# A change to a kernel

A Trainium2 kernel in Tile for eight cores. Each change is traced through the code before it is run; then its result is given, and at the end why.

## The reference

~~~python
import numpy as np
import jax
import jax.numpy as jnp
def _softmax(x, axis=-1):
    return jax.nn.softmax(x, axis=axis)
def _gelu(x):
    return jax.nn.gelu(x, approximate=True)
def _silu(x):
    return jax.nn.silu(x)
def _sigmoid(x):
    return jax.nn.sigmoid(x)
def _layernorm(x, axis=-1, eps=1e-05):
    m = jnp.mean(x, axis=axis, keepdims=True)
    v = jnp.var(x, axis=axis, keepdims=True)
    return (x - m) / jnp.sqrt(v + eps)
def _scatter_add(tgt, idx, src, axis=0):
    return tgt.at[idx].add(src)
def _segment_sum(src, seg, n):
    return jax.ops.segment_sum(src, seg, n)
kernel_name = 'mk_rec_standalone_d1_rec_r8_c248be'
def setup_float32(seed: int=0):
    np.random.seed(seed)
    _w = jnp.asarray
    def _rec_inputs():
        import jax
        import jax.numpy as jnp
        _rk = jax.random.key(0)
        r_feature = -0.0002422 + 0.999987 * jax.random.normal(jax.random.fold_in(_rk, 1), (512, 200, 64), jnp.float32)
        return r_feature
    r_feature = _rec_inputs()
    def _L0_rec_setup():
        import jax, jax.numpy as jnp
        import numpy as np
        B, F, E = (256, 200, 64)
        key = jax.random.key(0)
        k1, k2 = jax.random.split(key)
        feature = jax.random.normal(k1, (B, F, E), dtype=jnp.float32)
        weight = 0.01 * jax.random.normal(k2, (F, E, E), dtype=jnp.float32)
        return {'feature': feature, 'weight': weight}
    _L0_rec_all = _L0_rec_setup()
    _L0_rec_in = {k: v for k, v in _L0_rec_all.items() if k in ('weight',)}
    del _L0_rec_all
    return {'r_feature': r_feature, 'L0_rec_weight': _L0_rec_in['weight']}
def reference_float32(r_feature, L0_rec_weight):
    import jax
    import jax.numpy as jnp
    def _L0_rec_ref(feature, weight):
        import jax, jax.numpy as jnp
        import numpy as np
        B, F, E = (256, 200, 64)
        bilinear = jnp.einsum('bie,ied->bid', feature, weight)
        out = jnp.einsum('bid,bjd->bij', bilinear, feature)
        return out
    y = _L0_rec_ref(r_feature, L0_rec_weight)
    return y
_drawn_inputs = setup_float32
def setup_float32(seed=0):
    import zlib
    import numpy as np
    out = dict(_drawn_inputs(seed))
    spreads = {}
    factors = {}
    for name, (base, spread) in spreads.items():
        noise = np.random.default_rng([zlib.crc32(name.encode()), seed]).standard_normal(out[name].shape)
        drawn = base * np.exp(spread * noise) if base else spread * noise
        out[name] = jnp.asarray(drawn.astype(out[name].dtype))
    for name, factor in factors.items():
        out[name] = (out[name] * factor).astype(out[name].dtype)
    return out
def setup_inputs():
    return {k: jnp.asarray(v).astype(jnp.bfloat16) for k, v in setup_float32(0).items()}
def reference(**inputs):
    out = reference_float32(**{k: v.astype(jnp.float32) for k, v in inputs.items()})
    return jax.tree.map(lambda v: v.astype(jnp.bfloat16), out)
~~~

## The kernel

This version passes the check below.

~~~python
from concourse import mybir
import concourse.bass as bass
from concourse.masks import make_identity
BF = mybir.dt.bfloat16
F32 = mybir.dt.float32
I, E = 200, 64
GB = 32
U = 4
def input_shard_spec():
    return {}
def kernel(tc, ins, outs):
    nc = tc.nc
    f, w = ins["r_feature"], ins["L0_rec_weight"]
    out = outs[0]
    ng = 512 // GB
    with (
        tc.sbuf_pool(name="const", bufs=1) as cpool,
        tc.sbuf_pool(name="work", bufs=2) as pool,
        tc.sbuf_pool(name="stage", bufs=4) as spool,
        tc.psum_pool(name="pst", bufs=2) as pst,
        tc.psum_pool(name="psb", bufs=2) as psb,
        tc.psum_pool(name="psg", bufs=2) as psg,
    ):
        ident = cpool.tile([128, 128], BF, name="ident")
        make_identity(nc, ident[:])
        w2 = cpool.tile([128, 100, E], BF, name="w2")
        wv = w[:, :, :].rearrange("(i t) e d -> t e i d", t=2)
        for t in range(2):
            nc.sync.dma_start(out=w2[64 * t:64 * t + 64], in_=wv[t])
        eng = [nc.vector.tensor_copy, nc.scalar.copy]
        cnt = [0]
        def evac(o, i):
            eng[cnt[0] % 2](o, i)
            cnt[0] += 1
        for g in range(ng):
            fn = pool.tile([128, 50, E], BF, name="fn")
            nc.sync.dma_start(
                out=fn[:], in_=f[GB * g:GB * g + GB].rearrange("b (q r) e -> (b q) r e", q=4))
            ft = pool.tile([128, GB, 4, 25], BF, name="ft")
            for c in range(0, 25, 5):
                pt = pst.tile([128, 5, 128], BF, name="pt")
                for k in range(5):
                    nc.tensor.transpose(pt[:, k], fn[:, 2 * (c + k):2 * (c + k) + 2].rearrange("p t e -> p (t e)"), ident[:])
                evac(ft[:, :, :, c:c + 5], pt[:].rearrange("m k (b q) -> m b q k", q=4))
            ftf = ft[:].rearrange("m b q r -> m b (q r)")
            bt = pool.tile([128, GB, 2, 100], BF, name="bt")
            for c in range(0, 100, 16):
                n = min(16, 100 - c)
                pbs = [psb.tile([128, 16, GB], F32, name=f"pb{t}") for t in range(2)]
                for k in range(n):
                    for t in range(2):
                        s = slice(64 * t, 64 * t + 64)
                        for m in range(2):
                            nc.tensor.matmul(pbs[t][64 * m:64 * m + 64, k], lhsT=w2[s, c + k], rhs=ftf[s, :, c + k], start=True, stop=True)
                for t in range(2):
                    evac(bt[:, :, t, c:c + n], pbs[t][:, :n].rearrange("m p b -> m b p"))
            for u in range(0, GB, U):
                st = spool.tile([128, U, 2, 200], BF, name="st")
                for h in range(0, U, 2):
                    for t in range(2):
                        pg = psg.tile([128, 2, 2, 100], F32, name="pg")
                        s = slice(64 * t, 64 * t + 64)
                        for k in range(2):
                            b = u + h + k
                            for r in range(2):
                                nc.tensor.matmul(pg[:100, k, r], lhsT=bt[s, b, r], rhs=ftf[s, b], start=True, stop=True)
                        evac(st[:100, h:h + 2].rearrange("p b r (j t) -> p b r j t", t=2)[:, :, :, :, t], pg[:100])
                b0 = GB * g + u
                ov = out[b0:b0 + U].rearrange("b (p r) j -> p b (r j)", r=2)
                sv = st[:].rearrange("p b r j -> p b (r j)")
                nc.sync.dma_start(out=ov[:96], in_=sv[:96])
                nc.sync.dma_start(out=ov[96:], in_=sv[96:100])
~~~

## The check

Each version is built for the chip and then run in the instruction-level simulator with its race detector on. The run must end, and the outputs must be finite and agree with the reference within bounds. A version can fail by a data race, a semaphore race, a deadlock, NaN or inf, wrong values, a read of memory that it has not written, or a refusal by the build. The simulator fills memory that was never written with NaN and refuses most reads of bytes that still belong to an earlier tile. Tile gives a tile its slot at its first write; tiles of one tag take their slots in the order in which the code first writes them, while other ready work may be reordered; a deadlock over slots is found when the kernel is built. The race detector takes semaphore waits and drains, with what follows from them, as order. Queue order serves between TensorE's matmuls and transposes, except in the row-tile case below; on another engine it does not order a compute instruction's write after an earlier compute instruction's read, whatever the distance. It also counts as data races, when nothing orders them, two engines on one PSUM bank and 32-partition quadrant, reads included; two matmuls from different row tiles of one tiling mode into one bank and quadrant; and two Pool instructions in which different Q7 cores both read or both write the same 16 partitions, the cores being counted from each operand's start partition. A wait on an engine's compute instruction covers its earlier compute instructions. Most reads of SBUF or PSUM bytes last written under another tensor's name are refused, padding included.

## Change 1, to the kernel above

~~~diff
--- before.py
+++ after.py
@@ -1,72 +1,120 @@
 from concourse import mybir
-import concourse.bass as bass
+from concourse.libnrt import ArmIdentity, PhysicalAddress, get_dma_mask_from_physical
 from concourse.masks import make_identity
 BF = mybir.dt.bfloat16
 F32 = mybir.dt.float32
-I, E = 200, 64
+E = 64
+NB = 64
 GB = 32
 U = 4
+NU = NB // U
+S = 3
+NODE = 128
 def input_shard_spec():
-    return {}
+    return {"r_feature": (("core_a", "core_b", "hbm"), None, None)}
 def kernel(tc, ins, outs):
     nc = tc.nc
     f, w = ins["r_feature"], ins["L0_rec_weight"]
     out = outs[0]
-    ng = 512 // GB
+    phys_of = {ArmIdentity(k, n=NODE).logical: ArmIdentity(k, n=NODE).pa.phys for k in range(NODE)}
     with (
         tc.sbuf_pool(name="const", bufs=1) as cpool,
         tc.sbuf_pool(name="work", bufs=2) as pool,
-        tc.sbuf_pool(name="stage", bufs=4) as spool,
         tc.psum_pool(name="pst", bufs=2) as pst,
         tc.psum_pool(name="psb", bufs=2) as psb,
         tc.psum_pool(name="psg", bufs=2) as psg,
     ):
+        st = [cpool.tile([128, U, 2, 200], BF, name=f"st{k}") for k in range(NU)]
+        rcv = [[cpool.tile([128, U, 400], BF, name=f"rcv{r}_{s}") for s in range(S)] for r in range(7)]
+        fn = []
+        for g in range(2):
+            t = cpool.tile([128, 50, E], BF, name=f"fn{g}")
+            fn.append(t)
+        w2 = [cpool.tile([128, 25, E], BF, name=f"w2_{c}") for c in range(4)]
+        wv = w[:, :, :].rearrange("(c i t) e d -> c t e i d", t=2, c=4)
+        def load_f(g):
+            nc.sync.dma_start(
+                out=fn[g][:], in_=f[GB * g:GB * g + GB].rearrange("b (q r) e -> (b q) r e", q=4))
+        load_f(0)
+        for c in range(4):
+            for t in range(2):
+                nc.sync.dma_start(out=w2[c][64 * t:64 * t + 64], in_=wv[c, t])
+        load_f(1)
         ident = cpool.tile([128, 128], BF, name="ident")
         make_identity(nc, ident[:])
-        w2 = cpool.tile([128, 100, E], BF, name="w2")
-        wv = w[:, :, :].rearrange("(i t) e d -> t e i d", t=2)
-        for t in range(2):
-            nc.sync.dma_start(out=w2[64 * t:64 * t + 64], in_=wv[t])
         eng = [nc.vector.tensor_copy, nc.scalar.copy]
         cnt = [0]
         def evac(o, i):
             eng[cnt[0] % 2](o, i)
             cnt[0] += 1
-        for g in range(ng):
-            fn = pool.tile([128, 50, E], BF, name="fn")
-            nc.sync.dma_start(
-                out=fn[:], in_=f[GB * g:GB * g + GB].rearrange("b (q r) e -> (b q) r e", q=4))
+        for g in range(2):
             ft = pool.tile([128, GB, 4, 25], BF, name="ft")
             for c in range(0, 25, 5):
                 pt = pst.tile([128, 5, 128], BF, name="pt")
                 for k in range(5):
-                    nc.tensor.transpose(pt[:, k], fn[:, 2 * (c + k):2 * (c + k) + 2].rearrange("p t e -> p (t e)"), ident[:])
+                    src = fn[g][:, 2 * (c + k):2 * (c + k) + 2].rearrange("p t e -> p (t e)")
+                    nc.tensor.transpose(pt[:, k], src, ident[:])
                 evac(ft[:, :, :, c:c + 5], pt[:].rearrange("m k (b q) -> m b q k", q=4))
             ftf = ft[:].rearrange("m b q r -> m b (q r)")
             bt = pool.tile([128, GB, 2, 100], BF, name="bt")
-            for c in range(0, 100, 16):
-                n = min(16, 100 - c)
-                pbs = [psb.tile([128, 16, GB], F32, name=f"pb{t}") for t in range(2)]
-                for k in range(n):
+            for c in range(4):
+                for lo, n in ((0, 13), (13, 12)):
+                    pbs = [psb.tile([128, 13, GB], F32, name=f"pb{t}") for t in range(2)]
+                    for k in range(n):
+                        for t in range(2):
+                            s = slice(64 * t, 64 * t + 64)
+                            for m in range(2):
+                                nc.tensor.matmul(pbs[t][64 * m:64 * m + 64, k], lhsT=w2[c][s, lo + k],
+                                                 rhs=ftf[s, :, 25 * c + lo + k], start=True, stop=True)
                     for t in range(2):
-                        s = slice(64 * t, 64 * t + 64)
-                        for m in range(2):
-                            nc.tensor.matmul(pbs[t][64 * m:64 * m + 64, k], lhsT=w2[s, c + k], rhs=ftf[s, :, c + k], start=True, stop=True)
-                for t in range(2):
-                    evac(bt[:, :, t, c:c + n], pbs[t][:, :n].rearrange("m p b -> m b p"))
-            for u in range(0, GB, U):
-                st = spool.tile([128, U, 2, 200], BF, name="st")
+                        evac(bt[:, :, t, 25 * c + lo:25 * c + lo + n], pbs[t][:, :n].rearrange("m p b -> m b p"))
+            for u in range(GB // U):
+                sv = st[g * (GB // U) + u]
                 for h in range(0, U, 2):
                     for t in range(2):
                         pg = psg.tile([128, 2, 2, 100], F32, name="pg")
                         s = slice(64 * t, 64 * t + 64)
                         for k in range(2):
-                            b = u + h + k
+                            b = u * U + h + k
                             for r in range(2):
                                 nc.tensor.matmul(pg[:100, k, r], lhsT=bt[s, b, r], rhs=ftf[s, b], start=True, stop=True)
-                        evac(st[:100, h:h + 2].rearrange("p b r (j t) -> p b r j t", t=2)[:, :, :, :, t], pg[:100])
-                b0 = GB * g + u
-                ov = out[b0:b0 + U].rearrange("b (p r) j -> p b (r j)", r=2)
-                sv = st[:].rearrange("p b r j -> p b (r j)")
-                nc.sync.dma_start(out=ov[:96], in_=sv[:96])
-                nc.sync.dma_start(out=ov[96:], in_=sv[96:100])
+                        evac(sv[:100, h:h + 2].rearrange("p b r (j t) -> p b r j t", t=2)[:, :, :, :, t], pg[:100])
+        def store(b0, src):
+            ov = out[b0:b0 + U].rearrange("b (p r) j -> p b (r j)", r=2)
+            nc.sync.dma_start(out=ov[:96], in_=src[:96])
+            nc.sync.dma_start(out=ov[96:], in_=src[96:100])
+        mine = [t[:].rearrange("p b r j -> p b (r j)") for t in st]
+        shared = [t[:] for row in rcv for t in row]
+        with tc.collective(replica_groups=[list(range(8))], shared_outs=shared, sems=8 * S) as cc:
+            credit = cc.sems[7 * S:]
+            for arm in tc.SwitchCoreId([mybir.EngineType.Pool, mybir.EngineType.SP], n=NODE):
+                rank = arm.logical % 8
+                base = arm.logical - rank
+                if rank == 0:
+                    cc.wait_entry_barrier(synchronizes=[])
+                    for k in range(NU // 2):
+                        store(U * k, mine[k])
+                    for k in range(NU):
+                        for r in range(7):
+                            slot = rcv[r][k % S]
+                            src = phys_of[base + 1 + r]
+                            m = bin(get_dma_mask_from_physical(src, arm.pa.phys)).count("1")
+                            cc.wait_inc(cc.sems[r * S + k % S], m, acquire=[slot[:]])
+                            store(NB * (r + 1) + U * k, slot[:])
+                            if k + S < NU:
+                                pa = PhysicalAddress.from_phys(src)
+                                back = get_dma_mask_from_physical(arm.pa.phys, src)
+                                cc.remote_sem_update(credit[k % S], pid=pa.pnc, routing_id=pa.rid,
+                                                     dma_engine_mask=back & -back, release=[slot[:]])
+                        if k < NU // 2:
+                            store(U * (NU // 2 + k), mine[NU // 2 + k])
+                else:
+                    dst = phys_of[base]
+                    pa = PhysicalAddress.from_phys(dst)
+                    for k in range(NU):
+                        slot = rcv[rank - 1][k % S]
+                        if k >= S:
+                            cc.wait_inc(credit[k % S], 1, acquire_for_writing=[slot[:]], block_collective=True)
+                        cc.remote_dma(slot[:100], mine[k][:100], remote_sem=cc.sems[(rank - 1) * S + k % S],
+                                      pid=pa.pnc, routing_id=pa.rid,
+                                      dma_engine_mask=get_dma_mask_from_physical(arm.pa.phys, dst))
~~~

### Trace

1. The hunks in order.
- Imports: `bass` is replaced by `ArmIdentity`, `PhysicalAddress` and `get_dma_mask_from_physical`.
- Constants: `NB=64`, `NU=16`, `S=3`, `NODE=128`.
- `input_shard_spec` splits `r_feature` on axis 0, leaving 64 of 512 rows per core.
- Pools: the `stage` pool goes. Sixteen `st`, twenty-one `rcv`, two `fn` and four `w2_` tiles join `const`.
- Loads: `w` is loaded in four chunks between `load_f(0)` and `load_f(1)`.
- Compute: two groups instead of sixteen, with `pb` chunks of 13 and 12 pairs.
- Output: cores 1 to 7 send each `st` to rank 0 over 21 arrival and 3 credit semaphores; rank 0 stores all 512 rows.

2. Does SBUF hold it? Bytes per partition: `st` 16 × 3200 = 51200; `rcv` 21 × 3200 = 67200; `fn` 2 × 6400 = 12800; `w2_` 4 × 3200 = 12800; `ident` 256; `ft` 2 × 6400 = 12800; `bt` 2 × 12800 = 25600. The sum is 182656. The Trainium skill's SBUF page leaves about 208 KiB, so about 30,000 bytes remain. This counts each distinct `name=` as its own slot in `const`, as `pb{t}` does in the earlier code. PSUM: `pt` 1280 bytes × 2, `pb0` and `pb1` 13 × 32 × 4 = 1664 × 2 each, `pg` 1600 × 2. Each fits one 2 KiB bank, eight banks in all.

3. Do the weight chunks match the features? `"(c i t) e d -> c t e i d"` with c=4, t=2 gives i=25 and feature 50c+2i+t. For c=0, lo=0, k=0 the matmul takes `w2[0][s, 0]` and `ftf[s, :, 0]`. For c=2, lo=13, k=4 it takes `w2[2][s, 17]` and column 67, feature 134+t. For c=3, lo=13, k=11 it takes index 24 and column 99. `ftf` column q·25+r comes from `fn` feature 50q+2r+t, because partition (b q) holds fifty features. The two sides agree. The evacuation writes `bt` columns 25c+lo to 25c+lo+n, covering 0–12, 13–24, … 88–99 without a gap.

4. Are there PSUM conflicts? t=0 and t=1 are row tiles 0 and 64. They write separate tiles `pbs[0]` and `pbs[1]`, hence separate banks. `m` selects partitions 0–63 or 64–127 within one row tile, which queue order covers. `pg` is a new tile for every t, and reuse waits for its evacuation. The last chunk has n=12 and `[:, :n]` reads only written columns.

5. Do the `st` tiles get every byte that is read? For g=0, u=0, `sv = st[0]` and b = 0…3; for g=1, u=7, `sv = st[15]` and b = 28…31. Both h values and both t parities fill `[:100]`, all 4 × 2 × 200 elements. Readers are `src[:96]`, `src[96:100]` and `mine[k][:100]`, so partitions 100–127 are never read. No `st` is overwritten later, so no reader delays a writer. The one-slot `const` tags therefore never need a release.

6. Operands of the transfer: `slot[:100]` is [100, 4, 400] and `mine[k][:100]`, after `"p b r j -> p b (r j)"`, has the same shape. Rank 0 reads `slot` on 0–99 only, bytes the remote write supplied under that name. `ov` is [100, 4, 400]. Rows: k=0, r=0 starts at 64; k=7, r=3 at 256+28=284; k=15, r=6 at 448+60, ending at 512. Rank 0's own rows are 0–31 from the first loop and 32–63 from `U * (NU // 2 + k)` for k=0…7. All 512 rows are covered once.

7. Can the arrival count be wrong? Sender mask: `get_dma_mask_from_physical(arm.pa.phys, dst)`. Rank 0 counts the bits of `get_dma_mask_from_physical(src, arm.pa.phys)`. These are the same source and target in the same order, since `phys_of[base + 1 + r]` is sender rank r+1, whose row is `rank - 1` = r. Semaphore index r·3+k%3 matches on both sides; its largest value is 20. `credit` is 21, 22, 23 of 24 allocated.

8. Could two transfers on one arrival semaphore mix? The Trainium skill's DMA page warns that two DMAs in flight sharing a semaphore let a wait pass early. Sender k=0,1,2 use slots 0,1,2 without credit. k=3 reuses slot 0 and first runs `cc.wait_inc(credit[0], 1, ...)`. Rank 0 issues that credit only after `wait_inc` for k=0. So transfer 0 has fully counted before transfer 3 starts. k=8 needs the second credit on `credit[2]`, from k=5. k=15 needs the credit from k=12. One transfer per semaphore is in flight.

9. Do credits balance? `if k + S < NU` passes for k=0…12, thirteen credits per sender; `k >= S` waits for k=3…15, thirteen waits. Each credit uses `back & -back`, one bit, hence an increment of one under the mask-count convention used for arrivals. The k=3 credit follows arrival 3, which follows the sender's wait on credit 0, so credits on one semaphore do not pile up either.

10. Can a slot be overwritten while `store` still reads it? Both stores run on SP and only read. `remote_sem_update(..., release=[slot[:]])` names the whole slot after them, so the update depends on both reads completing, not merely being issued. The sender declares `acquire_for_writing=[slot[:]]` before `remote_dma`. The read-to-write edge across cores is closed by those two arguments.

11. Can the exchange deadlock? Rank 0 takes k outer, r inner. At k=0 all seven first sends need no credit. At k=3, r=6, its credit was issued at k=0, r=6. No sender's `wait_inc` waits directly for another sender. A sender waiting at k=3 waits on rank 0's trip 0, which waits only on transfers already permitted. At the end no credit is left unconsumed.

12. Readiness of rank 0: `wait_entry_barrier(synchronizes=[])` appears only in its arm. Senders have no printed barrier; whether the collective gives one at their first `remote_dma` is not in the printed lines. No rank writes `rcv` locally beforehand, and `const` reuses no bytes, so an early arrival has no earlier tenant to collide with. How the check takes `out` from cores that store nothing, and whether the shard axes follow `logical % 8`, are also unprinted.

13. Remaining risk: the Trainium skill's hang page warns of crossbar transposes beside remote writes. All transposes here are `nc.tensor.transpose`, so none is a DMA transpose.

14. Weighing: no printed line yields a fault. The riskiest new access is the sender's rewrite of `rcv[r][k % 3]` at k=3, closed by `release=[slot[:]]` paired with the credit wait. Residual doubt lies in the builder's entry barrier and in outputs of ranks 1–7. The forecast is a pass.

Verdict before the run: it passes the check (chance of passing: 75 in 100).

### Result

The version passed the check.

## Why change 1 passed

A near version failed with a data race:

~~~text
concourse.bass_interp.WorkerRaceCondition: Worker process crashed during simulation: 1 (exit code 1)
Worker 1 raised bass_rust.RaceCondition: Multi-core race on rcv_98: prior op issued by core 3, current op issued by core 3 (detected on core 0)
WRITE(rcv_98) without proper synchronization with prior op WRITE(rcv_98) that updates collective_3_88 to 16, but this WRITE only waited on collective_3_88 >= 0.
[cut]
~~~

From that version to this one:

~~~diff
--- before.py
+++ after.py
@@ -1,32 +1,120 @@
 from concourse import mybir
-import concourse.bass as bass
-from concourse.libnrt import PhysicalAddress, ArmIdentity, get_dma_mask_from_physical
+from concourse.libnrt import ArmIdentity, PhysicalAddress, get_dma_mask_from_physical
+from concourse.masks import make_identity
+BF = mybir.dt.bfloat16
+F32 = mybir.dt.float32
+E = 64
+NB = 64
+GB = 32
+U = 4
+NU = NB // U
+S = 3
+NODE = 128
 def input_shard_spec():
-    return {}
-NR = 8
+    return {"r_feature": (("core_a", "core_b", "hbm"), None, None)}
 def kernel(tc, ins, outs):
     nc = tc.nc
-    dt = mybir.dt.bfloat16
+    f, w = ins["r_feature"], ins["L0_rec_weight"]
     out = outs[0]
-    N = 128
-    phys_of = {ArmIdentity(k, n=N).logical: ArmIdentity(k, n=N).pa.phys for k in range(N)}
-    with tc.sbuf_pool(name="p", bufs=1) as pool:
-        st = pool.tile([128, 8, 400], dt, name="st")
-        rcv = pool.tile([128, 7, 8, 400], dt, name="rcv")
-        nc.vector.memset(st[:], 1.0)
-        with tc.collective(replica_groups=[list(range(8))], shared_outs=[rcv[:]], sems=8) as cc:
-            for arm in tc.SwitchCoreId([mybir.EngineType.Pool, mybir.EngineType.SP], n=N):
+    phys_of = {ArmIdentity(k, n=NODE).logical: ArmIdentity(k, n=NODE).pa.phys for k in range(NODE)}
+    with (
+        tc.sbuf_pool(name="const", bufs=1) as cpool,
+        tc.sbuf_pool(name="work", bufs=2) as pool,
+        tc.psum_pool(name="pst", bufs=2) as pst,
+        tc.psum_pool(name="psb", bufs=2) as psb,
+        tc.psum_pool(name="psg", bufs=2) as psg,
+    ):
+        st = [cpool.tile([128, U, 2, 200], BF, name=f"st{k}") for k in range(NU)]
+        rcv = [[cpool.tile([128, U, 400], BF, name=f"rcv{r}_{s}") for s in range(S)] for r in range(7)]
+        fn = []
+        for g in range(2):
+            t = cpool.tile([128, 50, E], BF, name=f"fn{g}")
+            fn.append(t)
+        w2 = [cpool.tile([128, 25, E], BF, name=f"w2_{c}") for c in range(4)]
+        wv = w[:, :, :].rearrange("(c i t) e d -> c t e i d", t=2, c=4)
+        def load_f(g):
+            nc.sync.dma_start(
+                out=fn[g][:], in_=f[GB * g:GB * g + GB].rearrange("b (q r) e -> (b q) r e", q=4))
+        load_f(0)
+        for c in range(4):
+            for t in range(2):
+                nc.sync.dma_start(out=w2[c][64 * t:64 * t + 64], in_=wv[c, t])
+        load_f(1)
+        ident = cpool.tile([128, 128], BF, name="ident")
+        make_identity(nc, ident[:])
+        eng = [nc.vector.tensor_copy, nc.scalar.copy]
+        cnt = [0]
+        def evac(o, i):
+            eng[cnt[0] % 2](o, i)
+            cnt[0] += 1
+        for g in range(2):
+            ft = pool.tile([128, GB, 4, 25], BF, name="ft")
+            for c in range(0, 25, 5):
+                pt = pst.tile([128, 5, 128], BF, name="pt")
+                for k in range(5):
+                    src = fn[g][:, 2 * (c + k):2 * (c + k) + 2].rearrange("p t e -> p (t e)")
+                    nc.tensor.transpose(pt[:, k], src, ident[:])
+                evac(ft[:, :, :, c:c + 5], pt[:].rearrange("m k (b q) -> m b q k", q=4))
+            ftf = ft[:].rearrange("m b q r -> m b (q r)")
+            bt = pool.tile([128, GB, 2, 100], BF, name="bt")
+            for c in range(4):
+                for lo, n in ((0, 13), (13, 12)):
+                    pbs = [psb.tile([128, 13, GB], F32, name=f"pb{t}") for t in range(2)]
+                    for k in range(n):
+                        for t in range(2):
+                            s = slice(64 * t, 64 * t + 64)
+                            for m in range(2):
+                                nc.tensor.matmul(pbs[t][64 * m:64 * m + 64, k], lhsT=w2[c][s, lo + k],
+                                                 rhs=ftf[s, :, 25 * c + lo + k], start=True, stop=True)
+                    for t in range(2):
+                        evac(bt[:, :, t, 25 * c + lo:25 * c + lo + n], pbs[t][:, :n].rearrange("m p b -> m b p"))
+            for u in range(GB // U):
+                sv = st[g * (GB // U) + u]
+                for h in range(0, U, 2):
+                    for t in range(2):
+                        pg = psg.tile([128, 2, 2, 100], F32, name="pg")
+                        s = slice(64 * t, 64 * t + 64)
+                        for k in range(2):
+                            b = u * U + h + k
+                            for r in range(2):
+                                nc.tensor.matmul(pg[:100, k, r], lhsT=bt[s, b, r], rhs=ftf[s, b], start=True, stop=True)
+                        evac(sv[:100, h:h + 2].rearrange("p b r (j t) -> p b r j t", t=2)[:, :, :, :, t], pg[:100])
+        def store(b0, src):
+            ov = out[b0:b0 + U].rearrange("b (p r) j -> p b (r j)", r=2)
+            nc.sync.dma_start(out=ov[:96], in_=src[:96])
+            nc.sync.dma_start(out=ov[96:], in_=src[96:100])
+        mine = [t[:].rearrange("p b r j -> p b (r j)") for t in st]
+        shared = [t[:] for row in rcv for t in row]
+        with tc.collective(replica_groups=[list(range(8))], shared_outs=shared, sems=8 * S) as cc:
+            credit = cc.sems[7 * S:]
+            for arm in tc.SwitchCoreId([mybir.EngineType.Pool, mybir.EngineType.SP], n=NODE):
                 rank = arm.logical % 8
+                base = arm.logical - rank
                 if rank == 0:
-                    cc.wait_entry_barrier(synchronizes=[rcv[:]])
-                    for r in range(1, 8):
-                        p0 = phys_of[arm.logical + r]
-                        m = bin(get_dma_mask_from_physical(p0, arm.pa.phys)).count("1")
-                        cc.wait_inc(cc.sems[r], m * NR, acquire=[rcv[:, r - 1]])
-                        nc.sync.dma_start(out=out[8 * r:8 * r + 8].rearrange("b (p r) j -> p b (r j)", r=2), in_=rcv[:100, r - 1])
+                    cc.wait_entry_barrier(synchronizes=[])
+                    for k in range(NU // 2):
+                        store(U * k, mine[k])
+                    for k in range(NU):
+                        for r in range(7):
+                            slot = rcv[r][k % S]
+                            src = phys_of[base + 1 + r]
+                            m = bin(get_dma_mask_from_physical(src, arm.pa.phys)).count("1")
+                            cc.wait_inc(cc.sems[r * S + k % S], m, acquire=[slot[:]])
+                            store(NB * (r + 1) + U * k, slot[:])
+                            if k + S < NU:
+                                pa = PhysicalAddress.from_phys(src)
+                                back = get_dma_mask_from_physical(arm.pa.phys, src)
+                                cc.remote_sem_update(credit[k % S], pid=pa.pnc, routing_id=pa.rid,
+                                                     dma_engine_mask=back & -back, release=[slot[:]])
+                        if k < NU // 2:
+                            store(U * (NU // 2 + k), mine[NU // 2 + k])
                 else:
-                    dst = phys_of[arm.logical - rank]
+                    dst = phys_of[base]
                     pa = PhysicalAddress.from_phys(dst)
-                    for k in range(NR):
-                        cc.remote_dma(rcv[:100, rank - 1], st[:100], remote_sem=cc.sems[rank], pid=pa.pnc, routing_id=pa.rid,
-                            dma_engine_mask=get_dma_mask_from_physical(arm.pa.phys, dst))
+                    for k in range(NU):
+                        slot = rcv[rank - 1][k % S]
+                        if k >= S:
+                            cc.wait_inc(credit[k % S], 1, acquire_for_writing=[slot[:]], block_collective=True)
+                        cc.remote_dma(slot[:100], mine[k][:100], remote_sem=cc.sems[(rank - 1) * S + k % S],
+                                      pid=pa.pnc, routing_id=pa.rid,
+                                      dma_engine_mask=get_dma_mask_from_physical(arm.pa.phys, dst))
~~~

The easiest place to break was the rewrite of a receive slot. A sender writes sixteen blocks through three slots, so trip 3 writes `rcv[rank - 1][0]` again. The near version did this bare: `for k in range(NR)` sent `st[:100]` eight times into `rcv[:100, rank - 1]`, all counted on `cc.sems[rank]`, with no wait between sends. The message says so: core 3's WRITE follows core 3's own earlier WRITE, which "updates collective_3_88 to 16", yet it "only waited on collective_3_88 >= 0".

Here a chain orders the two writes. `acquire=[slot[:]]` makes both reads in `store` wait for arrival k. `release=[slot[:]]` holds `remote_sem_update` until those reads are done. On the sender, `cc.wait_inc(credit[k % S], 1, ..., block_collective=True)` runs as a Pool wait and holds the next `remote_dma`. Without that flag this `wait_inc` executes nothing: it declares the coming count, and this core's later writes of the buffers in `acquire_for_writing=` wait for it.

The deciding rule, from the message and the DMA page of step 8, is that issue order does not order two DMA writes of the same bytes; a completed count does. The credit carries that count back, and it also leaves one transfer in flight per arrival semaphore. Thirteen credits per sender meet thirteen waits.

The trace in hindsight. The forecast was right. Steps 8 to 10 decided it: the credit chain. Step 10 is incomplete in "closed by those two arguments": `block_collective=True` is what makes the wait run and hold later sends, and the trace never quotes it. Whether `acquire_for_writing` alone would hold a `remote_dma`, whose destination lies on rank 0, is not settled by the printed lines. Step 8's order holds, but rank 0's `wait_inc` executes nothing itself; `acquire`, the stores and `release` carry it. The recounted numbers agree: 182656 bytes, about 30,000 bytes left, eight banks, index 20, thirteen credits.

Step 9 rested on the mask-count convention, and step 12 left entry readiness, the outputs of ranks 1–7 and the shard axes to unprinted lines. The pass settles these for the check only; a chip was not run.

To carry over. When remote writes reuse a receive slot, follow one reuse from arrival count through the reader's release to a sender wait that really executes (`block_collective=True`), and match credits to waits. Sends issued one after another are not ordered by that alone.
